# A change to a kernel

A Trainium2 kernel in raw Bass. Each change is traced through the code before it is run; then its result is given, and at the end why.

## The inputs

From the reference program:

~~~python
kernel_name = 'mk_vit_tower_d2_tok_img1024_r4_205bd2'
~~~

The reference program's inputs, by name, type and shape:

~~~text
x: float32 [16, 3, 96, 96]
L0_tok_W_lin: float32 [256, 768]
L0_tok_b_lin: float32 [256]
L0_tok_class_token: float32 [1, 1, 256]
L0_tok_position_embeddings: float32 [1, 37, 256]
L0_attn_Wq: float32 [256, 256]
L0_attn_Wk: float32 [256, 256]
L0_attn_Wv: float32 [256, 256]
L0_attn_Wo: float32 [256, 256]
L0_ffn_w_freq_real: float32 [256, 256]
L0_ffn_w_freq_imag: float32 [256, 256]
L0_ffn_bias: float32 [256]
L1_attn_in_proj_w: float32 [1024, 256]
L1_attn_conv_w: float32 [512, 64, 4]
L1_attn_conv_b: float32 [512]
L1_attn_ln_g: float32 [512]
L1_attn_ln_b: float32 [512]
L1_attn_fc_w: float32 [256, 512]
L1_attn_fc_b: float32 [256]
L1_attn_cproj_w: float32 [512, 256]
L1_attn_cproj_b: float32 [512]
L1_attn_out_w: float32 [256, 512]
L1_ffn_Wr: float32 [256, 16]
L1_ffn_br: float32 [16]
L1_ffn_W1: float32 [16, 256, 1024]
L1_ffn_b1: float32 [16, 1024]
L1_ffn_W2: float32 [16, 1024, 256]
L1_ffn_b2: float32 [16, 256]
~~~

## The kernel

This version passes the check below. Parts that the changes do not touch are left out, as marked.

~~~python
import numpy as np
import concourse.bass as bass
from concourse import mybir
from contextlib import ExitStack
F32 = mybir.dt.float32
BF16 = mybir.dt.bfloat16
I32 = mybir.dt.int32
ALU = mybir.AluOpType
ACT = mybir.ActivationFunctionType
AX = mybir.AxisListType
P = 128
IMAGES = 16
SEQ = 37
TOKENS = IMAGES * SEQ
HALF = TOKENS // 2
D = 256
DB = D // P
PATCH = 768
PB = PATCH // P
HEADS = 16
HD = D // HEADS
HPB = HEADS // DB
INNER = 512
IB = INNER // P
TAPS = 4
PADSEQ = SEQ + TAPS - 1
EPS = 1e-5
EXPERTS = 16
# ... lines 29 to 34 left out
ROWS = [P, P, P, P, TOKENS - 4 * P]
RT = len(ROWS)
WCOLS = DB * HIDDEN + HB * D + HB
RING = 4
ATT = [(h * HALF + o, n) for h in range(2) for o, n in ((0, 111), (111, 111), (222, 74))]
UNITS = [(t, b) for t in range(len(ATT)) for b in range(4)]
# ... lines 41 to 53 left out
def _vcolumns():
    at = 0
    for name, n in (("ffn_bias", DB), ("conv_b", IB), ("ln_g", IB), ("ln_b", IB), ("fc_b", DB),
                    ("cproj_b", IB)):
        VEC[name] = (at, n)
        at += n
# ... lines 60 to 93 stand in the diff
VBANKS = ABANKS = 3
def vit_tower_kernel(nc, patches, spec_w, spec_c, tok_w, tok_add, tok_sel, attn_w, consts, vecs,
                     inproj_w, conv_w, fc_w, cproj_w, out_w, router_w, router_b, experts, b2,
                     out):
    ctx = ExitStack()
    with ctx:
        def sb(name, shape, dt=F32):
            return ctx.enter_context(nc.sbuf_tensor(name, shape, dt))
# ... lines 102 to 114 left out
        tokw, inw, convw, fcw, cprojw = parts
        convw = convw.rearrange("p (m t) n -> p m t n", t=TAPS)
        xsT = late[:, 0:(TILES + AHEAD) * D].rearrange("p (j k n) -> p j k n", k=DB, n=P)
        tokadd = sb("tokadd", [SEQ + 2, D])
        toksel = sb("toksel", [SEQ + 2, HALF])
        attnm = sb("attnm", [P, 6 * DB * D])
        attnw = attnm[:, :].rearrange("p (x k n) -> p x k n", x=6, k=DB)
        outw = sb("outw", [P, IB, D])
# ... lines 123 to 127 left out
        xpatch = patchm[:, :].rearrange("p (k n) -> p k n", k=PB)
# ... lines 129 to 131 left out
        res = patchm[:, 0:IB * TOKENS].rearrange("p (k n) -> p k n", k=IB)
        base = patchm[:, 0:RT * D].rearrange("p (t c) -> p t c", t=RT)
        xrow = patchm[:, RT * D:2 * RT * D].rearrange("p (t c) -> p t c", t=RT)
        vals = spec[0:AW, 0:len(ATT) * HEADS // 2 * PAIRW].rearrange("p (t a n) -> p t a n", t=len(ATT), n=PAIRW)
        gate = spec[:, 0:IB * TOKENS].rearrange("p (k n) -> p k n", k=IB)
        hn = gate
# ... lines 138 to 140 left out
        sq = keym[:, :].rearrange("p (h k n) -> p h k n", h=2, k=IB)
        kheads = wexp[:, 1:4, :].rearrange("p u c -> p (u c)")[:, 0:HEADS * TOKENS].rearrange(
            "p (m e n) -> p m e n", m=DB, e=HPB)
        hid = keym[:, 0:HB * P].rearrange("p (m n) -> p m n", m=HB)
        hpad = attnm[:, 0:IB * IMAGES * PADSEQ].rearrange("p (k i s) -> p k i s", k=IB, i=IMAGES)
        hT = sb("hT", [P, DB, TOKENS])
        xn = sb("xn", [P, DB, TOKENS])
        fcs = xn
        cen = sb("cen", [P, IB, TOKENS])
        qT = cen[:, 0:2, :]
        oT = cen[:, 2:4, :]
        std = sb("std", [P, 2, HALF])
        rstd = sb("rstd", [P, 2, HALF])
# ... lines 154 to 160 stand in the diff
        maskb = sb("maskb", [AW, 4, AW], BF16)
        smax = sb("smax", [AW, 3, 4])
        psums = sb("psums", [AW, 2, 4])
        rden = sb("rden", [AW, 2, 4])
        prob = sb("prob", [P, RT, EXPERTS])
        rtmp = sb("rtmp", [P, RT, EXPERTS])
        pick = sb("pick", [P, 2, RT, EXPERTS])
        both = sb("both", [P, RT, EXPERTS])
        gates = sb("gates", [P, RT, EXPERTS])
        slotv = sb("slotv", [P, RT, EXPERTS])
# ... lines 171 to 182 left out
        def c(name, rows=P):
            at, n = CONST[name]
            return cst[0:rows, at:at + n]
        def vcol(name, m):
            at, _ = VEC[name]
            return vec[:, at + m:at + m + 1]
# ... lines 189 to 195 left out
        const_in, spec_in, tok_in, attn_in, rest_in = (
            sem(n) for n in ("const_in", "spec_in", "tok_in", "attn_in", "rest_in"))
        v_full, v_read = sem("v_full"), sem("v_read")
        a_full, a_read = sem("a_full"), sem("a_read")
        squared = sem("squared")
        xn_ready = sem("xn_ready")
        k_rotated = sem("k_rotated")
        k_split = sem("k_split")
        eps_ready = sem("eps_ready")
        vals_zero = sem("vals_zero")
        hpad_zero = sem("hpad_zero")
        zeros_ready = sem("zeros_ready")
        bf16_consts = sem("bf16_consts")
        q_ready = sem("q_ready")
# ... lines 210 to 213 left out
        o_ready = sem("o_ready")
        dve_step = sem("dve_step")
# ... lines 216 to 239 left out
        def _(sp):
# ... lines 241 to 250 left out
            sp.dma_start(convw, conv_w).then_inc(rest_in, 16)
            sp.dma_start(fcw, fc_w).then_inc(rest_in, 16)
            sp.dma_start(cprojw, cproj_w).then_inc(rest_in, 16)
            sp.dma_start(outw[:, :, :], out_w).then_inc(rest_in, 16)
            sp.dma_start(routerw[:, :, :], router_w).then_inc(rest_in, 16)
            sp.dma_start(routerb[:, :], router_b).then_inc(rest_in, 16)
            sp.dma_start(b2s[:, :], b2).then_inc(rest_in, 16)
            for e in range(RING):
                if e == 1:
                    sp.wait_ge(v_full, VNUM["score", len(UNITS) - 1] + 1)
                sp.dma_start(wexp[:, e, :], experts[e]).then_inc(w_in[e], 16)
            sp.wait_ge(zeros_ready, 1)
            sp.dma_start(slot_rows.rearrange("(t p) c -> p t c", p=P),
                         zeros.unsqueeze(1).to_broadcast([P, SLOTS // P, D])).then_inc(y_out, 16)
            sp.wait_ge(scattered, 2 * RT * 16)
# ... lines 266 to 269 left out
            def expert(e, u, following):
                first, end = tiles_of(sp, e)
# ... lines 272 to 286 left out
            for t in range(RT):
                sp.wait_ge(final, t + 1)
                sp.dma_start(out[t * P:t * P + ROWS[t], :], base[0:ROWS[t], t, :]).then_inc(stored, 16)
            sp.wait_ge(stored, 16 * RT)
        @block.gpsimd
        def _(pool):
# ... lines 293 to 306 stand in the diff
                pool.wait_ge(a_read, ANUM["xrow", t] + 1)
                for k in range(2):
                    nc.gpsimd.indirect_dma_start(
                        out=slot_rows, out_offset=bass.IndirectOffsetOnAxis(slot[0:ROWS[t], k, t:t + 1], 0),
                        in_=xrow[0:ROWS[t], t, :], in_offset=None).then_inc(scattered, 16)
# ... lines 312 to 322 left out
            pool.wait_ge(gathered, 32 * RT)
            pool.wait_ge(stored, 16 * RT)
        @block.tensor
        def _(pe):
            order = {"v": 0, "a": 0}
            def fill(key):
                if key in VNUM:
                    n = VNUM[key]
                    assert n == order["v"], (key, n, order)
                    order["v"] += 1
                    if n >= VBANKS:
                        pe.wait_ge(v_read, n - VBANKS + 1)
                    return vb(key)
                n = ANUM[key]
                assert n == order["a"], (key, n, order)
                order["a"] += 1
                if n >= ABANKS:
                    pe.wait_ge(a_read, n - ABANKS + 1)
                return ab(key)
            def linear(key, dst, lhs, rhs, more=None):
                pairs = list(zip(lhs, rhs)) + (more or [])
                for k, (l, r) in enumerate(pairs):
                    mm = nc.tensor.matmul(dst, l, r, start=k == 0, stop=k == len(pairs) - 1)
                mm.then_inc(v_full if key in VNUM else a_full, 1)
# ... lines 347 to 363 stand in the diff
            for part in range(2):
                for j in range(DB):
                    b = fill(("spec_a", part, j))
                    js = slice(j * P, (j + 1) * P)
                    first, second = ((wr, co), (wi, si)) if part == 0 else ((wi, co), (wr, ns))
# ... lines 369 to 391 stand in the diff
                for m in range(DB):
                    ms = slice(m * P, (m + 1) * P)
                    for x in ("q", "k"):
                        for r in range(2):
                            w = attnw[:, 2 * (x == "k") + r]
# ... lines 397 to 413 stand in the diff
                    m, e = four // 2, 4 * (four % 2)
                    nc.tensor.matmul(b[0:n, 0:4 * n].rearrange("p (a q) -> p a q", a=4), qT[:, m, c0:c0 + n],
                                     kheads[:, m, e:e + 4, c0:c0 + n],
                                     start=False, stop=True).then_inc(v_full, 1)
                if 0 <= u - 3 < len(UNITS):
                    w = u - 3
                    n = ATT[UNITS[w][0]][1]
                    b = fill(("pt", w))
                    pe.wait_ge(probs_normal, w + 1)
                    for a in range(4):
                        mm = nc.tensor.transpose(b[0:n, a * n:(a + 1) * n], pr[0:n, w % 4, a * n:(a + 1) * n],
                                                 ident[0:n, 0:n])
                    mm.then_inc(a_full, 1)
                if 0 <= u - 4 < len(UNITS):
                    w = u - 4
                    t, four = UNITS[w]
                    n = ATT[t][1]
                    pe.wait_ge(a_read, ANUM["pt", w] + 1)
                    if four == 0 and t >= 2:
                        pe.wait_ge(o_ready, t - 1)
                    for a in range(4):
                        pair, odd = 2 * four + a // 2, a % 2
                        m, at = pair // 4, 32 * (pair % 4)
                        mm = nc.tensor.matmul(obank[t % 2][at:at + 32, m * n:(m + 1) * n],
                                              vals[0:n, t, pair, odd * HD:odd * HD + 2 * HD],
# ... lines 439 to 477 stand in the diff
                for k in range(DB):
                    nc.tensor.matmul(b[0:ROWS[t], t * EXPERTS:(t + 1) * EXPERTS], xn[:, k, ts],
# ... lines 480 to 492 stand in the diff
                for s in range(t + 1):
                    nc.tensor.matmul(b[:, t * EXPERTS:(t + 1) * EXPERTS],
                                     c("tri") if s == t else c("ones"),
                                     both[:, s, :], start=s == 0, stop=s == t)
            for t in range(RT):
                mm = nc.tensor.matmul(b[0:EXPERTS, RT * EXPERTS:RT * EXPERTS + 1], both[:, t, :],
                                      c("ones")[:, 0:1], start=t == 0, stop=t == RT - 1)
            mm.then_inc(v_full, 1)
# ... lines 501 to 503 left out
            for g in range(2):
                b = fill(("gt", g))
                for t in ((0, 1, 2, 3), (4,))[g]:
                    mm = nc.tensor.transpose(b[0:EXPERTS, (t % 4) * P:(t % 4 + 1) * P], gates[:, t, :], ident)
                mm.then_inc(v_full, 1)
            for t in range(RT):
                b = fill(("b2", t))
                pe.wait_ge(v_read, VNUM["gt", t // 4] + 1)
                linear(("b2", t), b[0:ROWS[t], 0:D], [gT[:, t * P:t * P + ROWS[t]]], [b2s[:, :]])
            pe.wait_ge(v_read, len(VJOBS))
            pe.wait_ge(a_read, len(AJOBS))
            def turn(rows, j):
                for k in range(DB):
                    mm = nc.tensor.transpose(xs_bank[:, k * P:(k + 1) * P], rows[:, k * P:(k + 1) * P], ident)
                mm.then_inc(xs_turned, 1)
# ... lines 519 to 524 left out
            with pe.Fori(0, EXPERTS // RING) as g:
                for u in range(RING):
# ... lines 527 to 529 left out
                    with pe.Fori(first, end) as j:
                        pe.wait_ge(w_in[u], g * 16 + 16)
                        pe.wait_ge(xs_copied, j + 1)
                        for up_bank, full, m0 in ((up_bank_a, up_a, 0), (up_bank_b, up_b, 4)):
                            for i in range(4):
                                m = m0 + i
                                for k in range(DB):
                                    mm = nc.tensor.matmul(
# ... lines 538 to 540 left out
                            mm.then_inc(full, 1)
# ... lines 542 to 545 left out
                        for m in range(HB):
                            if m == HB // 2:
                                pe.wait_ge(relu_b, j + 1)
                            mm = nc.tensor.matmul(y_bank[:, 0:D], hid[:, m, :], w2[:, m, :],
                                                  start=m == 0, stop=m == HB - 1)
                        mm.then_inc(down, 1)
        @block.scalar
        def _(act):
            def take(key):
                act.wait_ge(a_full, ANUM[key] + 1)
# ... lines 556 to 586 stand in the diff
                values = b[0:n, 0:D].rearrange("p (a x d) -> p a x d", x=2, d=HD)
                nc.scalar.activation(vals[0:n, t, :, 0:HD], values[:, :, 0, :], ACT.Copy)
                nc.scalar.activation(vals[0:n, t, :, 2 * HD:3 * HD], values[:, :, 1, :], ACT.Copy).then_inc(a_read, 1)
            for u in range(len(UNITS) + 4):
                if u < len(UNITS):
                    n = ATT[UNITS[u][0]][1]
                    act.wait_ge(v_read, VNUM["score", u] + 1)
                    if u >= 4:
                        act.wait_ge(a_full, ANUM["pt", u - 4] + 1)
                    nc.scalar.activation(pr[0:n, u % 4, 0:4 * n], sc[0:n, u % 2, 0:4 * n], ACT.Exp,
                                         scale=HD ** -0.5).then_inc(probs_ready, 1)
                if 0 <= u - 3 < len(UNITS):
                    w = u - 3
                    n = ATT[UNITS[w][0]][1]
                    b = take(("pt", w))
# ... lines 602 to 607 stand in the diff
                    act.wait_ge(pv_done, u - 3)
# ... lines 609 to 633 stand in the diff
                    b1 = wexp[:, u, WCOLS - HB:WCOLS]
                    first, end = tiles_of(act, g * RING + u)
                    with act.Fori(first, end) as j:
                        act.wait_ge(up_a, j + 1)
                        for i in range(4):
                            r = nc.scalar.activation(hid[:, i, :], up_bank_a[:, i * P:(i + 1) * P], ACT.Relu,
                                                     bias=b1[:, i:i + 1])
# ... lines 641 to 643 left out
                        nc.scalar.activation(ysb[:, :], y_bank[:, 0:D], ACT.Copy).then_inc(y_ready, 1)
        @block.vector
        def _(dve):
            steps = [0]
            def then(ins):
                steps[0] += 1
                ins.then_inc(dve_step, 1)
                dve.wait_ge(dve_step, steps[0])
            def take(key):
                dve.wait_ge(v_full, VNUM[key] + 1)
# ... lines 654 to 677 stand in the diff
            nc.vector.tensor_copy(identb[:, :], c("ident")).then_inc(bf16_consts, 1)
            nc.vector.tensor_copy(maskb[:, :, :], c("attmask", AW).unsqueeze(1).to_broadcast([AW, 4, AW])
                                  ).then_inc(bf16_consts, 1)
            for part in range(2):
# ... lines 682 to 691 stand in the diff
                        if x == "k":
                            dve.wait_ge(q_ready, 2 * h + m + 1)
                        elif 2 * h + m:
                            dve.wait_ge(k_rotated, 2 * h + m)
                        for r, (tmp, table) in enumerate(((rot1, "cos"), (rot2, "sin"))):
                            b = take((x, h, m, r))
                            nc.vector.tensor_tensor(
                                tmp[:, :].rearrange("p (i s) -> p i s", s=SEQ),
                                b[:, 0:HALF].rearrange("p (i s) -> p i s", s=SEQ),
                                c(table).unsqueeze(1).to_broadcast([P, 8, SEQ]), ALU.mult).then_inc(v_read, 1)
                        dve.wait_ge(v_read, VNUM[x, h, m, 1] + 1)
                        if x == "q":
# ... lines 704 to 712 stand in the diff
                    n = ATT[UNITS[u][0]][1]
                    b = take(("score", u))
                    s4 = b[0:n, 0:4 * n].rearrange("p (a q) -> p a q", a=4)
                    then(nc.vector.tensor_reduce(smax[0:n, u % 3, :], s4, AX.X, ALU.max))
                    if u >= 2:
                        dve.wait_ge(probs_ready, u - 1)
                    nc.vector.tensor_tensor(sc[0:n, u % 2, 0:4 * n].rearrange("p (a q) -> p a q", a=4), s4,
                                            smax[0:n, u % 3, :].unsqueeze(2).to_broadcast([n, 4, n]), ALU.subtract
                                            ).then_inc(v_read, 1)
                if u >= 1:
                    w = u - 1
                    n = ATT[UNITS[w][0]][1]
                    dve.wait_ge(probs_ready, w + 1)
                    then(nc.vector.tensor_reduce(
                        psums[0:n, w % 2, :], pr[0:n, w % 4, 0:4 * n].rearrange("p (a q) -> p a q", a=4), AX.X, ALU.add))
# ... lines 728 to 771 stand in the diff
            def over_tiles(x):
                return x.unsqueeze(1).to_broadcast(wide)
            pb, tmp, iota = prob[:, :, :], rtmp[:, :, :], over_tiles(c("iota16"))
            b = take(("logits",))
            nc.vector.tensor_copy(prob[:, 0:4, :], b[:, 0:4 * EXPERTS].rearrange("p (t e) -> p t e", t=4))
            nc.vector.tensor_copy(prob[0:ROWS[4], 4, :], b[0:ROWS[4], 4 * EXPERTS:5 * EXPERTS]).then_inc(v_read, 1)
            dve.wait_ge(v_read, VNUM["logits",] + 1)
            then(nc.vector.tensor_reduce(red[:, 0, :], pb, AX.X, ALU.max))
            nc.vector.tensor_tensor(pb, pb, each(red[:, 0, :]), ALU.subtract).then_inc(shifted, 1)
# ... lines 781 to 784 left out
            src = pb
            for k in range(2):
# ... lines 787 to 791 left out
                if k == 0:
                    then(nc.vector.scalar_tensor_tensor(out=tmp, in0=pick[:, 0, :, :], scalar=-4.0, in1=pb,
                                                        op0=ALU.mult, op1=ALU.add))
                    src = tmp
            then(nc.vector.tensor_tensor(both[:, :, :], pick[:, 0, :, :], pick[:, 1, :, :], ALU.add))
            nc.vector.tensor_tensor(both[:, :, :], both[:, :, :], each(c("valid")), ALU.mult).then_inc(picked, 1)
# ... lines 798 to 802 left out
            nc.vector.tensor_copy(count[:, :], b[0:EXPERTS, RT * EXPERTS:RT * EXPERTS + 1]).then_inc(v_read, 1)
            dve.wait_ge(v_read, VNUM["pos",] + 1)
# ... lines 805 to 945 left out
~~~

## The check

Each version is built for the chip and then run in the instruction-level simulator with its race detector on. The run must end, and the outputs must be finite and agree with the reference within bounds. A version can fail by a data race, a semaphore race, a deadlock, NaN or inf, wrong values, a read of memory that it has not written, or a refusal by the build. The simulator fills memory that was never written with NaN and refuses most reads of bytes that still belong to an earlier tile.

## Change 1, to the kernel above

~~~diff
--- before.py
+++ after.py
@@ -60,34 +60,31 @@
     return at
 NVEC = _vcolumns()
 def _jobs():
-    v, a = [], []
-    v += [("spec_a", part, j) for part in range(2) for j in range(DB)]
-    v += [("spec_m", d) for d in range(DB)]
-    a += [("tok", h, m) for h in range(2) for m in range(DB)]
-    def norm(n):
-        a.extend([("var", n, 0), ("var", n, 1)])
-        return [("mean", n, 0), ("mean", n, 1)]
-    v += norm(0)
+    def each(name, h, blocks):
+        return [(name, h, m) for m in range(blocks)]
+    v = [("spec_a", part, j) for part in range(2) for j in range(DB)]
+    v += [("mean", 0, 0), ("mean", 0, 1)] + [("spec_m", d) for d in range(DB)]
     v += [(x, h, m, r) for h in range(2) for m in range(DB) for x in ("q", "k") for r in range(2)]
-    a += [("v", t) for t in range(len(ATT))]
     v += [("score", u) for u in range(len(UNITS))]
-    a += [("pt", u) for u in range(len(UNITS))]
-    v += [("wo", h, m) for h in range(2) for m in range(DB)]
-    v += norm(1)
-    v += [("ffn", h, m) for h in range(2) for m in range(DB)]
-    v += norm(2)
-    v += [("inh", h, m) for h in range(2) for m in range(IB)]
-    a += [("gate", h, m) for h in range(2) for m in range(IB)]
-    v += [("conv", h, m) for h in range(2) for m in range(IB)]
-    v += norm(3)
-    a += [("fc", h, m) for h in range(2) for m in range(DB)]
-    v += [("cproj", h, m) for h in range(2) for m in range(IB)]
-    v += [("out", h, m) for h in range(2) for m in range(DB)]
-    v += norm(4)
+    v += each("wo", 0, DB) + [("mean", 1, 0)] + each("ffn", 0, DB)
+    v += [("wo", 1, 0), ("mean", 2, 0), ("wo", 1, 1), ("mean", 1, 1)] + each("inh", 0, IB)
+    v += each("ffn", 1, DB) + [("mean", 2, 1)] + each("inh", 1, IB)
+    v += each("conv", 0, IB) + [("conv", 1, 0), ("mean", 3, 0)] + each("conv", 1, IB)[1:] + [("mean", 3, 1)]
+    v += each("cproj", 0, IB) + each("out", 0, DB) + [("mean", 4, 0)]
+    v += each("cproj", 1, IB) + each("out", 1, DB) + [("mean", 4, 1)]
     v += [("logits",), ("pos",), ("offset",), ("gt", 0), ("gt", 1)]
     v += [("b2", t) for t in range(RT)]
-    a += [("xrow", t) for t in range(RT)] + [("hrow", t) for t in range(RT)]
+    a = each("tok", 0, DB) + each("tok", 1, DB) + [("var", 0, 0), ("var", 0, 1)]
+    a += [("v", t) for t in range(len(ATT))]
+    a += [("pt", u) for u in range(len(UNITS))]
+    a += [("var", 1, 0), ("var", 2, 0), ("var", 1, 1)] + each("gate", 0, IB)
+    a += [("var", 2, 1)] + each("gate", 1, IB) + [("var", 3, 0)] + each("fc", 0, DB)
+    a += [("var", 3, 1)] + each("fc", 1, DB) + [("var", 4, 0)]
+    a += [("hrow", 0), ("hrow", 1), ("var", 4, 1)] + [("hrow", t) for t in range(2, RT)]
+    a += [("xrow", t) for t in range(RT)]
     return v, a
+NORMS = [(0, 0), (0, 1), (1, 0), (2, 0), (1, 1), (2, 1), (3, 0), (3, 1), (4, 0), (4, 1)]
+NORMALISED = [(0, 0), (0, 1), (2, 0), (2, 1), (3, 0), (3, 1), (4, 0), (4, 1)]
 VJOBS, AJOBS = _jobs()
 VNUM = {k: n for n, k in enumerate(VJOBS)}
 ANUM = {k: n for n, k in enumerate(AJOBS)}
@@ -154,7 +151,7 @@
         eps = sb("eps", [P, 1])
         spa = sb("spa", [P, 2, DB, D])
         specm = sb("specm", [P, DB, D])
-        kr = sb("kr", [P, HALF])
+        kr = sb("kr", [P, DB, HALF])
         rot1 = sb("rot1", [P, HALF])
         rot2 = sb("rot2", [P, HALF])
         identb = sb("identb", [P, P], BF16)
@@ -293,14 +290,14 @@
             nc.gpsimd.memset(eps[:, :], EPS).then_inc(eps_ready, 1)
             pool.wait_ge(v_full, VNUM["spec_m", 1] + 1)
             nc.gpsimd.memset(vals, 0.0).then_inc(vals_zero, 1)
+            pool.wait_ge(a_full, ANUM["v", len(ATT) - 1] + 1)
+            nc.gpsimd.memset(hpad, 0.0).then_inc(hpad_zero, 1)
             for u in range(len(UNITS)):
                 n = ATT[UNITS[u][0]][1]
                 pool.wait_ge(sums_ready, u + 1)
                 p4 = pr[0:n, u % 4, 0:4 * n].rearrange("p (a q) -> p a q", a=4)
                 nc.gpsimd.tensor_tensor(p4, p4, rden[0:n, u % 2, :].unsqueeze(2).to_broadcast([n, 4, n]), ALU.mult
                                         ).then_inc(probs_normal, 1)
-            pool.wait_ge(v_full, VNUM["wo", 1, 1] + 1)
-            nc.gpsimd.memset(hpad, 0.0).then_inc(hpad_zero, 1)
             pool.wait_ge(slots_ready, 1)
             pool.wait_ge(y_out, 16)
             for t in range(RT):
@@ -347,17 +344,23 @@
             def cols(h):
                 return slice(h * HALF, (h + 1) * HALF)
             ident, means = c("ident"), c("means")
-            def norm_sums(n, src, blocks, ready):
-                for h in range(2):
-                    ready(h)
-                    b = fill(("mean", n, h))
-                    linear(("mean", n, h), b[:, 0:HALF], [means] * blocks,
-                           [src[:, k, cols(h)] for k in range(blocks)])
-                for h in range(2):
-                    b = fill(("var", n, h))
-                    pe.wait_ge(squared, 2 * n + h + 1)
-                    linear(("var", n, h), b[:, 0:HALF], [means] * blocks,
-                           [sq[:, h, k, :] for k in range(blocks)])
+            def mean(n, h, src, blocks):
+                linear(("mean", n, h), fill(("mean", n, h))[:, 0:HALF], [means] * blocks,
+                       [src[:, k, cols(h)] for k in range(blocks)])
+            def var(n, h, blocks):
+                b = fill(("var", n, h))
+                pe.wait_ge(squared, NORMS.index((n, h)) + 1)
+                linear(("var", n, h), b[:, 0:HALF], [means] * blocks, [sq[:, h, k, :] for k in range(blocks)])
+            def read_out(*key):
+                if key in VNUM:
+                    pe.wait_ge(v_read, VNUM[key] + 1)
+                else:
+                    pe.wait_ge(a_read, ANUM[key] + 1)
+            def dense(name, h, blocks, w, src, depth, first=0):
+                for m in blocks:
+                    linear((name, h, m), fill((name, h, m))[:, 0:HALF],
+                           [w[:, k, first + m * P:first + (m + 1) * P] for k in range(depth)],
+                           [src[:, k, cols(h)] for k in range(depth)])
             pe.wait_ge(spec_in, 32)
             wr, wi = specw[:, 0], specw[:, 1]
             co, si, ns = specc[:, 0], specc[:, 1], specc[:, 2]
@@ -369,23 +372,33 @@
                     linear(("spec_a", part, j), b[:, 0:D],
                            [w[:, k, js] for w, _ in (first, second) for k in range(DB)],
                            [f[:, k, :] for _, f in (first, second) for k in range(DB)])
-            pe.wait_ge(v_read, VNUM["spec_a", 1, 1] + 1)
-            for d in range(DB):
+            def spec_m(d):
                 b = fill(("spec_m", d))
                 ds = slice(d * P, (d + 1) * P)
                 linear(("spec_m", d), b[:, 0:D],
                        [spa[:, part, k, ds] for part in range(2) for k in range(DB)],
                        [f[:, k, :] for f in (co, ns) for k in range(DB)])
             pe.wait_ge(tok_in, 64)
-            for h in range(2):
-                for m in range(DB):
-                    b = fill(("tok", h, m))
-                    ms = slice(m * P, (m + 1) * P)
-                    linear(("tok", h, m), b[:, 0:HALF], [tokw[:, k, ms] for k in range(PB)],
-                           [xpatch[:, k, cols(h)] for k in range(PB)],
-                           [(tokadd[:, ms], toksel[:, :])])
+            def tok(h, m):
+                b = fill(("tok", h, m))
+                ms = slice(m * P, (m + 1) * P)
+                linear(("tok", h, m), b[:, 0:HALF], [tokw[:, k, ms] for k in range(PB)],
+                       [xpatch[:, k, cols(h)] for k in range(PB)],
+                       [(tokadd[:, ms], toksel[:, :])])
+            tok(0, 0)
+            tok(0, 1)
+            tok(1, 0)
             pe.wait_ge(const_in, 16)
-            norm_sums(0, hT, DB, lambda h: pe.wait_ge(a_read, ANUM["tok", h, 1] + 1))
+            read_out("tok", 0, 1)
+            mean(0, 0, hT, DB)
+            tok(1, 1)
+            var(0, 0, DB)
+            read_out("tok", 1, 1)
+            mean(0, 1, hT, DB)
+            read_out("spec_a", 1, 1)
+            spec_m(0)
+            var(0, 1, DB)
+            spec_m(1)
             pe.wait_ge(attn_in, 16)
             for h in range(2):
                 pe.wait_ge(xn_ready, h + 1)
@@ -397,17 +410,18 @@
                             b = fill((x, h, m, r))
                             linear((x, h, m, r), b[:, 0:HALF], [w[:, k, ms] for k in range(DB)],
                                    [xn[:, k, cols(h)] for k in range(DB)])
-            for t, (c0, n) in enumerate(ATT):
-                b = fill(("v", t))
-                linear(("v", t), b[0:n, 0:D], [xn[:, k, c0:c0 + n] for k in range(DB)],
-                       [attnw[:, 4, k, :] for k in range(DB)])
+                for t in range(3 * h, 3 * h + 3):
+                    c0, n = ATT[t]
+                    linear(("v", t), fill(("v", t))[0:n, 0:D], [xn[:, k, c0:c0 + n] for k in range(DB)],
+                           [attnw[:, 4, k, :] for k in range(DB)])
             pe.wait_ge(bf16_consts, 2)
-            pe.wait_ge(k_split, 4)
-            pe.wait_ge(q_ready, 4)
             for u in range(len(UNITS) + 4):
                 if u < len(UNITS):
                     t, four = UNITS[u]
                     c0, n = ATT[t]
+                    if four == 0 and t in (0, 3):
+                        pe.wait_ge(k_split, 2 + 2 * (t // 3))
+                        pe.wait_ge(q_ready, 2 + 2 * (t // 3))
                     b = fill(("score", u))
                     nc.tensor.matmul(b[0:n, 0:4 * n].rearrange("p (a q) -> p a q", a=4), identb[0:n, 0:n],
                                      maskb[0:n, :, 0:n], start=True, stop=False)
@@ -439,39 +453,84 @@
                                               prT[0:n, w % 2, a * n:(a + 1) * n],
                                               start=not odd, stop=bool(odd))
                     mm.then_inc(pv_done, 1)
-            def halves(name, blocks, w, src, depth, ready):
-                for h in range(2):
-                    ready(h)
-                    for m in range(blocks):
-                        b = fill((name, h, m))
-                        linear((name, h, m), b[:, 0:HALF], [w[:, k, m * P:(m + 1) * P] for k in range(depth)],
-                               [src[:, k, cols(h)] for k in range(depth)])
-            halves("wo", DB, attnw[:, 5], oT, DB, lambda h: pe.wait_ge(o_ready, 3 * h + 3))
-            norm_sums(1, hT, DB, lambda h: pe.wait_ge(v_read, VNUM["wo", h, 1] + 1))
-            halves("ffn", DB, specm[:, :, :], xn, DB, lambda h: pe.wait_ge(xn_ready, 2 + h + 1))
-            norm_sums(2, hT, DB, lambda h: pe.wait_ge(v_read, VNUM["ffn", h, 1] + 1))
+                if u == len(UNITS):
+                    dense("wo", 0, range(DB), attnw[:, 5], oT, DB)
+                elif u == len(UNITS) + 1:
+                    read_out("wo", 0, 1)
+                    mean(1, 0, hT, DB)
+                elif u == len(UNITS) + 2:
+                    var(1, 0, DB)
+                elif u == len(UNITS) + 3:
+                    dense("ffn", 0, range(DB), specm[:, :, :], cen, DB)
+            pe.wait_ge(o_ready, 6)
+            dense("wo", 1, [0], attnw[:, 5], oT, DB)
+            read_out("ffn", 0, 1)
+            mean(2, 0, hT, DB)
+            dense("wo", 1, [1], attnw[:, 5], oT, DB)
+            read_out("wo", 1, 1)
+            mean(1, 1, hT, DB)
+            var(2, 0, DB)
             pe.wait_ge(rest_in, 9 * 16)
-            for h in range(2):
-                pe.wait_ge(xn_ready, 4 + h + 1)
-                for part, name in enumerate(("inh", "gate")):
-                    for m in range(IB):
-                        b = fill((name, h, m))
-                        linear((name, h, m), b[:, 0:HALF],
-                               [inw[:, k, part * INNER + m * P:part * INNER + (m + 1) * P] for k in range(DB)],
-                               [xn[:, k, cols(h)] for k in range(DB)])
-            for h in range(2):
-                for m in range(IB):
-                    b = fill(("conv", h, m))
-                    pe.wait_ge(v_read, VNUM["inh", h, m] + 1)
-                    linear(("conv", h, m), b[:, 0:HALF].rearrange("p (i s) -> p i s", s=SEQ),
-                           [convw[:, m, tap, :] for tap in range(TAPS)],
-                           [hpad[:, m, 8 * h:8 * h + 8, tap:tap + SEQ] for tap in range(TAPS)])
-            norm_sums(3, res, IB, lambda h: pe.wait_ge(v_read, VNUM["conv", h, 3] + 1))
-            halves("fc", DB, fcw, hn, IB, lambda h: pe.wait_ge(xn_ready, 6 + h + 1))
-            halves("cproj", IB, cprojw, fcs, DB, lambda h: pe.wait_ge(a_read, ANUM["fc", h, 1] + 1))
-            halves("out", DB, outw, cen, IB, lambda h: pe.wait_ge(v_read, VNUM["cproj", h, 3] + 1))
-            norm_sums(4, hT, DB, lambda h: pe.wait_ge(v_read, VNUM["out", h, 1] + 1))
-            pe.wait_ge(xn_ready, 10)
+            dense("inh", 0, [0, 1, 2], inw, cen, DB)
+            var(1, 1, DB)
+            dense("inh", 0, [3], inw, cen, DB)
+            dense("ffn", 1, range(DB), specm[:, :, :], cen, DB)
+            pe.wait_ge(xn_ready, NORMALISED.index((2, 0)) + 1)
+            dense("gate", 0, [0, 1], inw, xn, DB, INNER)
+            read_out("ffn", 1, 1)
+            mean(2, 1, hT, DB)
+            dense("gate", 0, [2, 3], inw, xn, DB, INNER)
+            var(2, 1, DB)
+            dense("inh", 1, range(IB), inw, cen, DB)
+            pe.wait_ge(xn_ready, NORMALISED.index((2, 1)) + 1)
+            dense("gate", 1, range(IB), inw, xn, DB, INNER)
+            def conv(h, m):
+                read_out("inh", h, m)
+                linear(("conv", h, m), fill(("conv", h, m))[:, 0:HALF].rearrange("p (i s) -> p i s", s=SEQ),
+                       [convw[:, m, tap, :] for tap in range(TAPS)],
+                       [hpad[:, m, 8 * h:8 * h + 8, tap:tap + SEQ] for tap in range(TAPS)])
+            for m in range(IB):
+                conv(0, m)
+            conv(1, 0)
+            read_out("conv", 0, 3)
+            mean(3, 0, res, IB)
+            conv(1, 1)
+            conv(1, 2)
+            var(3, 0, IB)
+            conv(1, 3)
+            read_out("conv", 1, 3)
+            mean(3, 1, res, IB)
+            pe.wait_ge(xn_ready, NORMALISED.index((3, 0)) + 1)
+            dense("fc", 0, range(DB), fcw, hn, IB)
+            var(3, 1, IB)
+            read_out("fc", 0, 1)
+            dense("cproj", 0, range(IB), cprojw, fcs, DB)
+            read_out("cproj", 0, 3)
+            dense("out", 0, range(DB), outw, cen, IB)
+            pe.wait_ge(xn_ready, NORMALISED.index((3, 1)) + 1)
+            dense("fc", 1, [0], fcw, hn, IB)
+            read_out("out", 0, 1)
+            mean(4, 0, hT, DB)
+            dense("fc", 1, [1], fcw, hn, IB)
+            var(4, 0, DB)
+            read_out("fc", 1, 1)
+            dense("cproj", 1, range(IB), cprojw, fcs, DB)
+            read_out("cproj", 1, 3)
+            dense("out", 1, range(DB), outw, cen, IB)
+            def rows(name, src, t):
+                b = fill((name, t))
+                for m in range(DB):
+                    mm = nc.tensor.transpose(b[0:ROWS[t], m * P:(m + 1) * P],
+                                             src[:, m, t * P:t * P + ROWS[t]], ident)
+                mm.then_inc(a_full, 1)
+            rows("hrow", hT, 0)
+            read_out("out", 1, 1)
+            mean(4, 1, hT, DB)
+            rows("hrow", hT, 1)
+            var(4, 1, DB)
+            for t in range(2, RT):
+                rows("hrow", hT, t)
+            pe.wait_ge(xn_ready, len(NORMALISED))
             b = fill(("logits",))
             for t in range(RT):
                 ts = slice(t * P, t * P + ROWS[t])
@@ -480,13 +539,8 @@
                                      routerw[:, k, :], start=k == 0, stop=False)
                 mm = nc.tensor.matmul(b[0:ROWS[t], t * EXPERTS:(t + 1) * EXPERTS], c("ones", 1)[:, 0:ROWS[t]], routerb[:, :], start=False, stop=True)
             mm.then_inc(v_full, 1)
-            for name, src in (("xrow", xn), ("hrow", hT)):
-                for t in range(RT):
-                    b = fill((name, t))
-                    for m in range(DB):
-                        mm = nc.tensor.transpose(b[0:ROWS[t], m * P:(m + 1) * P],
-                                                 src[:, m, t * P:t * P + ROWS[t]], ident)
-                    mm.then_inc(a_full, 1)
+            for t in range(RT):
+                rows("xrow", xn, t)
             pe.wait_ge(picked, 1)
             b = fill(("pos",))
             for t in range(RT):
@@ -556,31 +610,43 @@
                 return ab(key)
             def cols(h):
                 return slice(h * HALF, (h + 1) * HALF)
-            def squares(n, blocks):
-                for h in range(2):
-                    act.wait_ge(v_read, VNUM["mean", n, h] + 1)
-                    nc.scalar.activation(sq[:, h, 0:blocks, :], cen[:, 0:blocks, cols(h)], ACT.Square
-                                         ).then_inc(squared, 1)
-                for h in range(2):
-                    b = take(("var", n, h))
-                    if n:
-                        act.wait_ge(xn_ready, 2 * n - 1 + h)
-                    nc.scalar.activation(std[:, h, :], b[:, 0:HALF], ACT.Sqrt, bias=eps[:, :],
-                                         scale=D / (blocks * P)).then_inc(a_read, 1)
+            def square(n, h, blocks):
+                act.wait_ge(v_read, VNUM["mean", n, h] + 1)
+                nc.scalar.activation(sq[:, h, 0:blocks, :], cen[:, 0:blocks, cols(h)], ACT.Square
+                                     ).then_inc(squared, 1)
+            def deviation(n, h, blocks):
+                nc.scalar.activation(std[:, h, :], take(("var", n, h))[:, 0:HALF], ACT.Sqrt, bias=eps[:, :],
+                                     scale=D / (blocks * P)).then_inc(a_read, 1)
+            def gates_of(h):
+                for m in range(IB):
+                    nc.scalar.activation(gate[:, m, cols(h)], take(("gate", h, m))[:, 0:HALF], ACT.Silu
+                                         ).then_inc(a_read, 1)
+            def fc_of(h):
+                for m in range(DB):
+                    nc.scalar.activation(fcs[:, m, cols(h)], take(("fc", h, m))[:, 0:HALF], ACT.Silu,
+                                         bias=vcol("fc_b", m)).then_inc(a_read, 1)
+            def rows(name, dst, t):
+                nc.scalar.activation(dst[0:ROWS[t], t, :], take((name, t))[0:ROWS[t], 0:D], ACT.Copy
+                                     ).then_inc(a_read, 1)
             for h in range(2):
                 for m in range(DB):
                     b = take(("tok", h, m))
                     nc.scalar.activation(hT[:, m, cols(h)], b[:, 0:HALF], ACT.Copy).then_inc(a_read, 1)
             act.wait_ge(eps_ready, 1)
-            squares(0, DB)
+            square(0, 0, DB)
+            deviation(0, 0, DB)
+            square(0, 1, DB)
+            deviation(0, 1, DB)
             act.wait_ge(const_in, 16)
-            for h in range(2):
-                for m in range(DB):
-                    act.wait_ge(k_rotated, 2 * h + m + 1)
-                    for e in range(HPB):
-                        kk = nc.scalar.activation(kheads[:, m, e, cols(h)], kr[:, :], ACT.Copy,
-                                                  scale=c("headmask")[:, e:e + 1])
+            def split_keys(h, m, heads):
+                act.wait_ge(k_rotated, 2 * h + m + 1)
+                for e in heads:
+                    kk = nc.scalar.activation(kheads[:, m, e, cols(h)], kr[:, m, :], ACT.Copy,
+                                              scale=c("headmask")[:, e:e + 1])
+                if e == HPB - 1:
                     kk.then_inc(k_split, 1)
+            for m in range(DB):
+                split_keys(0, m, range(HPB))
             act.wait_ge(vals_zero, 1)
             for t, (c0, n) in enumerate(ATT):
                 b = take(("v", t))
@@ -602,6 +668,8 @@
                     if w >= 2:
                         act.wait_ge(pv_done, w - 1)
                     nc.scalar.activation(prT[0:n, w % 2, 0:4 * n], b[0:n, 0:4 * n], ACT.Copy).then_inc(a_read, 1)
+                if u < DB * HPB // 2:
+                    split_keys(1, 2 * u // HPB, range(2 * u % HPB, 2 * u % HPB + 2))
                 if 0 <= u - 4 < len(UNITS) and UNITS[u - 4][1] == 3:
                     t = UNITS[u - 4][0]
                     c0, n = ATT[t]
@@ -609,25 +677,36 @@
                     nc.scalar.activation(oT[:, :, c0:c0 + n],
                                          obank[t % 2][:, 0:2 * n].rearrange("p (m n) -> p m n", m=2),
                                          ACT.Copy).then_inc(o_ready, 1)
-            squares(1, DB)
-            squares(2, DB)
-            for h in range(2):
-                for m in range(IB):
-                    b = take(("gate", h, m))
-                    nc.scalar.activation(gate[:, m, cols(h)], b[:, 0:HALF], ACT.Silu).then_inc(a_read, 1)
-            squares(3, IB)
-            for h in range(2):
-                for m in range(DB):
-                    b = take(("fc", h, m))
-                    nc.scalar.activation(fcs[:, m, cols(h)], b[:, 0:HALF], ACT.Silu, bias=vcol("fc_b", m)
-                                         ).then_inc(a_read, 1)
-            squares(4, DB)
+                if u == len(UNITS) + 1:
+                    square(1, 0, DB)
+                elif u == len(UNITS) + 2:
+                    deviation(1, 0, DB)
+            square(2, 0, DB)
+            deviation(2, 0, DB)
+            square(1, 1, DB)
+            deviation(1, 1, DB)
+            gates_of(0)
+            square(2, 1, DB)
+            deviation(2, 1, DB)
+            gates_of(1)
+            square(3, 0, IB)
+            deviation(3, 0, IB)
+            fc_of(0)
+            square(3, 1, IB)
+            deviation(3, 1, IB)
+            fc_of(1)
+            square(4, 0, DB)
+            deviation(4, 0, DB)
+            rows("hrow", base, 0)
+            rows("hrow", base, 1)
+            square(4, 1, DB)
+            deviation(4, 1, DB)
+            for t in range(2, RT):
+                rows("hrow", base, t)
             act.wait_ge(shifted, 1)
             nc.scalar.activation(rtmp[:, :, :], prob[:, :, :], ACT.Exp).then_inc(exped, 1)
-            for name, dst in (("xrow", xrow), ("hrow", base)):
-                for t in range(RT):
-                    b = take((name, t))
-                    nc.scalar.activation(dst[0:ROWS[t], t, :], b[0:ROWS[t], 0:D], ACT.Copy).then_inc(a_read, 1)
+            for t in range(RT):
+                rows("xrow", xrow, t)
             act.wait_ge(slots_ready, 1)
             with act.Fori(0, EXPERTS // RING) as g:
                 for u in range(RING):
@@ -654,24 +733,23 @@
                 return vb(key)
             def cols(h):
                 return slice(h * HALF, (h + 1) * HALF)
-            def norm(n, x, blocks, dst):
-                share = D / (blocks * P)
-                for h in range(2):
-                    b = take(("mean", n, h))
-                    nc.vector.scalar_tensor_tensor(
-                        out=cen[:, 0:blocks, cols(h)], in0=b[:, 0:HALF].unsqueeze(1).to_broadcast([P, blocks, HALF]),
-                        scalar=-share, in1=x[:, :, cols(h)], op0=ALU.mult, op1=ALU.add).then_inc(v_read, 1)
-                for h in range(2):
-                    dve.wait_ge(a_read, ANUM["var", n, h] + 1)
-                    then(nc.vector.reciprocal(rstd[:, h, :], std[:, h, :]))
-                    r = nc.vector.tensor_tensor(dst[:, :, cols(h)], cen[:, 0:blocks, cols(h)],
-                                                rstd[:, h, :].unsqueeze(1).to_broadcast([P, blocks, HALF]), ALU.mult)
-                    if blocks == IB:
-                        then(r)
-                        for m in range(blocks):
-                            r = nc.vector.tensor_scalar(dst[:, m, cols(h)], dst[:, m, cols(h)], vcol("ln_g", m),
-                                                        vcol("ln_b", m), ALU.mult, ALU.add)
-                    r.then_inc(xn_ready, 1)
+            def centre(n, h, x, blocks):
+                b = take(("mean", n, h))
+                nc.vector.scalar_tensor_tensor(
+                    out=cen[:, 0:blocks, cols(h)], in0=b[:, 0:HALF].unsqueeze(1).to_broadcast([P, blocks, HALF]),
+                    scalar=-D / (blocks * P), in1=x[:, :, cols(h)], op0=ALU.mult, op1=ALU.add).then_inc(v_read, 1)
+            def inverse(n, h):
+                dve.wait_ge(a_read, ANUM["var", n, h] + 1)
+                then(nc.vector.reciprocal(rstd[:, h, :], std[:, h, :]))
+            def normalise(n, h, blocks, dst):
+                r = nc.vector.tensor_tensor(dst[:, :, cols(h)], cen[:, 0:blocks, cols(h)],
+                                            rstd[:, h, :].unsqueeze(1).to_broadcast([P, blocks, HALF]), ALU.mult)
+                if blocks == IB:
+                    then(r)
+                    for m in range(blocks):
+                        r = nc.vector.tensor_scalar(dst[:, m, cols(h)], dst[:, m, cols(h)], vcol("ln_g", m),
+                                                    vcol("ln_b", m), ALU.mult, ALU.add)
+                r.then_inc(xn_ready, 1)
             nc.vector.memset(zeros, 0.0).then_inc(zeros_ready, 1)
             then(nc.vector.memset(prob[:, :, :], 0.0))
             dve.wait_ge(const_in, 16)
@@ -682,10 +760,13 @@
                 for j in range(DB):
                     b = take(("spec_a", part, j))
                     nc.vector.tensor_copy(spa[:, part, j, :], b[:, 0:D]).then_inc(v_read, 1)
+            centre(0, 0, hT, DB)
+            centre(0, 1, hT, DB)
             for d in range(DB):
                 b = take(("spec_m", d))
                 nc.vector.tensor_scalar(specm[:, d, :], b[:, 0:D], 1.0 / D, None, ALU.mult).then_inc(v_read, 1)
-            norm(0, hT, DB, xn)
+                inverse(0, d)
+                normalise(0, d, DB, xn)
             for h in range(2):
                 for m in range(DB):
                     for x in ("q", "k"):
@@ -704,9 +785,9 @@
                             nc.vector.tensor_tensor(qT[:, m, cols(h)], rot1[:, :], rot2[:, :], ALU.add
                                                     ).then_inc(q_ready, 1)
                         else:
-                            if 2 * h + m:
-                                dve.wait_ge(k_split, 2 * h + m)
-                            nc.vector.tensor_tensor(kr[:, :], rot1[:, :], rot2[:, :], ALU.add
+                            if h:
+                                dve.wait_ge(k_split, m + 1)
+                            nc.vector.tensor_tensor(kr[:, m, :], rot1[:, :], rot2[:, :], ALU.add
                                                     ).then_inc(k_rotated, 1)
             for u in range(len(UNITS) + 1):
                 if u < len(UNITS):
@@ -728,44 +809,81 @@
                     if w >= 2:
                         dve.wait_ge(probs_normal, w - 1)
                     nc.vector.reciprocal(rden[0:n, w % 2, :], psums[0:n, w % 2, :]).then_inc(sums_ready, 1)
-            def add_to_stream(name, bias):
-                for h in range(2):
-                    for m in range(DB):
-                        b = take((name, h, m))
-                        if bias is None:
-                            r = nc.vector.tensor_tensor(hT[:, m, cols(h)], b[:, 0:HALF], hT[:, m, cols(h)], ALU.add)
-                        else:
-                            r = nc.vector.scalar_tensor_tensor(
-                                out=hT[:, m, cols(h)], in0=b[:, 0:HALF], scalar=vcol(bias, m),
-                                in1=hT[:, m, cols(h)], op0=ALU.add, op1=ALU.add)
-                        r.then_inc(v_read, 1)
-            add_to_stream("wo", None)
-            norm(1, hT, DB, xn)
-            dve.wait_ge(rest_in, 9 * 16)
-            add_to_stream("ffn", "ffn_bias")
-            norm(2, hT, DB, xn)
-            dve.wait_ge(hpad_zero, 1)
-            for h in range(2):
+            def add_to_stream(name, h, m):
+                b = take((name, h, m))
+                nc.vector.tensor_tensor(hT[:, m, cols(h)], b[:, 0:HALF], hT[:, m, cols(h)], ALU.add
+                                        ).then_inc(v_read, 1)
+            def ffn(h):
+                for m in range(DB):
+                    b = take(("ffn", h, m))
+                    divided = (rot1, rot2)[m]
+                    then(nc.vector.tensor_tensor(divided[:, :], b[:, 0:HALF], rstd[:, h, :], ALU.mult))
+                    nc.vector.scalar_tensor_tensor(
+                        out=hT[:, m, cols(h)], in0=divided[:, :], scalar=vcol("ffn_bias", m),
+                        in1=hT[:, m, cols(h)], op0=ALU.add, op1=ALU.add).then_inc(v_read, 1)
+            def inh(h):
                 for m in range(IB):
                     b = take(("inh", h, m))
-                    nc.vector.tensor_copy(hpad[:, m, 8 * h:8 * h + 8, TAPS - 1:PADSEQ],
-                                          b[:, 0:HALF].rearrange("p (i s) -> p i s", s=SEQ)).then_inc(v_read, 1)
-            for h in range(2):
-                for m in range(IB):
-                    b = take(("conv", h, m))
-                    dve.wait_ge(a_read, ANUM["gate", h, m] + 1)
-                    nc.vector.scalar_tensor_tensor(out=res[:, m, cols(h)], in0=b[:, 0:HALF], scalar=vcol("conv_b", m),
-                                                   in1=gate[:, m, cols(h)], op0=ALU.add, op1=ALU.mult
-                                                   ).then_inc(v_read, 1)
-            norm(3, res, IB, hn)
-            for h in range(2):
+                    nc.vector.tensor_tensor(hpad[:, m, 8 * h:8 * h + 8, TAPS - 1:PADSEQ],
+                                            b[:, 0:HALF].rearrange("p (i s) -> p i s", s=SEQ),
+                                            rstd[:, h, :].rearrange("p (i s) -> p i s", s=SEQ), ALU.mult
+                                            ).then_inc(v_read, 1)
+            def conv(h, m):
+                b = take(("conv", h, m))
+                dve.wait_ge(a_read, ANUM["gate", h, m] + 1)
+                nc.vector.scalar_tensor_tensor(out=res[:, m, cols(h)], in0=b[:, 0:HALF], scalar=vcol("conv_b", m),
+                                               in1=gate[:, m, cols(h)], op0=ALU.add, op1=ALU.mult
+                                               ).then_inc(v_read, 1)
+            def cproj(h):
                 for m in range(IB):
                     b = take(("cproj", h, m))
                     nc.vector.scalar_tensor_tensor(out=cen[:, m, cols(h)], in0=b[:, 0:HALF], scalar=vcol("cproj_b", m),
                                                    in1=res[:, m, cols(h)], op0=ALU.add, op1=ALU.add
                                                    ).then_inc(v_read, 1)
-            add_to_stream("out", None)
-            norm(4, hT, DB, xn)
+            dve.wait_ge(rest_in, 9 * 16)
+            add_to_stream("wo", 0, 0)
+            add_to_stream("wo", 0, 1)
+            centre(1, 0, hT, DB)
+            inverse(1, 0)
+            ffn(0)
+            add_to_stream("wo", 1, 0)
+            centre(2, 0, hT, DB)
+            add_to_stream("wo", 1, 1)
+            centre(1, 1, hT, DB)
+            inverse(2, 0)
+            dve.wait_ge(hpad_zero, 1)
+            inh(0)
+            normalise(2, 0, DB, xn)
+            inverse(1, 1)
+            ffn(1)
+            centre(2, 1, hT, DB)
+            inverse(2, 1)
+            normalise(2, 1, DB, xn)
+            inh(1)
+            for m in range(IB):
+                conv(0, m)
+            conv(1, 0)
+            centre(3, 0, res, IB)
+            conv(1, 1)
+            inverse(3, 0)
+            conv(1, 2)
+            normalise(3, 0, IB, hn)
+            conv(1, 3)
+            centre(3, 1, res, IB)
+            inverse(3, 1)
+            normalise(3, 1, IB, hn)
+            cproj(0)
+            add_to_stream("out", 0, 0)
+            add_to_stream("out", 0, 1)
+            centre(4, 0, hT, DB)
+            inverse(4, 0)
+            normalise(4, 0, DB, xn)
+            cproj(1)
+            add_to_stream("out", 1, 0)
+            add_to_stream("out", 1, 1)
+            centre(4, 1, hT, DB)
+            inverse(4, 1)
+            normalise(4, 1, DB, xn)
             wide = [P, RT, EXPERTS]
             def each(x):
                 return x.unsqueeze(2).to_broadcast(wide)
~~~

### Trace

1. Hunks in order.
- `_jobs`: new orders of the v and a bank rings, plus `NORMS` and `NORMALISED`.
- `kr` becomes [P, DB, HALF], 1184 more bytes per partition.
- Pool: the `hpad` memset moves before the softmax loop, behind a_full of ("v", 5).
- PE head: `mean`, `var`, `read_out`, `dense`; tok, mean, var and spec_m interleave; v tiles follow each half.
- Score loop: per-half waits on `k_split` and `q_ready`; wo 0, mean/var (1,0) and ffn 0 enter the tail.
- PE tail: all later layers interleave by half; hrow precedes xrow.
- ACT: `square`, `deviation`, `split_keys`, no `xn_ready` wait; base rows move earlier.
- DVE: `centre`, `inverse`, `normalise`; ffn and inh read `cen` products and multiply by `rstd`; rot1/rot2 are reused.

2. Ring order. PE v fills: spec_a 0..3, mean00, mean01, spec_m0, spec_m1, q/k, scores, wo00, wo01, mean10, ffn00, ffn01, wo10, mean20, wo11, mean11, inh0 x4, ffn1 x2, mean21, inh1 x4, conv0 x4, conv10, mean30, conv11..13, mean31, cproj0, out0, mean40, cproj1, out1, mean41. Up to mean41 this equals `v`, and DVE takes the same order. The a fills: tok x4, var00, var01, v0..5, pt0..23, var10, var20, var11, gate0 x4, var21, gate1 x4, var30, fc0, var31, fc1, var40, hrow0, hrow1, var41, hrow2..4, xrow. At u=26, pt 23 is filled before var10. The ACT order matches, and no assert fires.

3. Start-up deadlock? var(0,0) needs squared 1; ACT squares after copying tok(1,1), which PE issued already. `centre(0,1)` needs mean01, issued after `read_out("tok", 1, 1)`. DVE's `inverse(0, 0)` follows spec_m0, and spec_m1 is issued after var(0,1), which needs only squared 2. PE waits `xn_ready` 1 afterwards. It moves.

4. Can the hpad memset destroy live weights? `hpad` covers 4·16·40 = 2560 columns of attnm; slot x starts at 512x, so `attnw[:, 5]` starts at 2560 and is untouched. Slots 0..4 have their last reader in ("v", 5), behind all q/k matmuls; matmuls complete in program order. `pool.wait_ge(a_full, ANUM["v", len(ATT) - 1] + 1)` covers them. v3 needs a_read of v0, ACT needs `vals_zero`, and Pool gives that before this wait. Closed.

5. Keys. DVE in half 1 waits `k_split` m+1 before overwriting `kr[:, m]`; ACT gives 1 and 2 before the v copies. Half 1 splitting runs at u=0..7: u=0 heads 0,1 of m=0; u=3 heads 6,7 and k_split=3; u=7 heads 6,7 of m=1 and k_split=4. PE waits for 4 at u=12. ACT's u=7 needs score 7, pt 4 and pv 3, all issued by PE's u=7. Scores of t=0..2 read columns 0..295, while ACT writes 296..591. No cycle and no overlap.

6. Loop tail. Does wo 0 at u=24 see oT of half 0? At u=24, w=20, t=5, four=0, so PE waited `o_ready` ≥ 4. Yes. DVE's last loop trip needs probs_ready 24 (ACT u=23), then it adds wo 0. ACT at u=25 copies pt 22 and waits for centre(1,0); PE issued mean10 at u=25. At u=26 PE issues pt 23 and pv 22, then var10 with squared 3 = NORMS.index + 1. ACT takes pt 23 needing pv_done 22, then var10. At u=27 pv 23 precedes ffn 0 and ACT stores oT for o_ready 6. No cycle.

7. `cen` shares qT (blocks 0:2) and oT (2:4). centre(1,0) writes blocks 0:2 after mean10, behind every score. centre(2,0) writes half 0 after mean20, issued behind ffn 0's reads. centre(1,1) and centre(2,1) leave oT alone; mean21 stands behind ffn 1. PE's ffn 0 read follows centre(1,0) through squared 3; inh 0 follows squared 4; ffn 1 follows squared 5 in var(1,1); inh 1 follows squared 6. centre(3,h) writes four blocks after all wo and inh matmuls. cproj(0) overwrites after normalise(3,0), through PE's `xn_ready` wait; cproj(1) likewise.

8. Is `std` overwritten too early without the dropped wait? deviation(2,0) follows square(2,0), which waits for centre(2,0), after inverse(1,0) on DVE, whose `then` waits for completion. deviation(2,1) follows centre(2,1), after inverse(1,1). The pairs (2,h)/(3,h) and (3,h)/(4,h) have the same shape. `sq[:, h]` is rewritten only after ACT took the previous var of that half. `rstd`: ffn(0) reads it under `then` before inverse(2,0); inh(0) and normalise(2,0) precede inverse(3,0) through the mean chain. rot1 in ffn(1) follows its ffn(0) reader through mean20.

9. Mathematics. `rstd` is per token and equal on every partition; W·(cen·rstd) = (W·cen)·rstd, since the contraction is over channels. The ffn bias is added after the multiply; inh had no bias. The causal taps read hpad after scaling, so token mixing sees normalised values. Gate still reads normalised xn. Scale and share are unchanged.

10. inh03's fill waits for the read of inh00; DVE first needs inverse(2,0) and `hpad_zero`, both upstream. gate 0 waits xn_ready 3, given after inh(0). read_out("ffn",1,1) needs inverse(1,1), var11 already issued. var21 needs ACT past gates_of(0), whose matmuls are issued. mean31 needs the read of conv13, after normalise(3,0), whose var30 precedes conv13. cproj03 needs DVE past normalise(3,1), whose var31 was issued after fc 0. var40 needs ACT past fc_of(1), and fc11 precedes it. No cycle.

11. Aliases at the end. gate/hn over vals: gates_of(0) comes after pv_done 24. normalise(3,0) writes hn half 0 after conv(0,·) read it; `conv(1, 2)` and `conv(1, 3)` use half 1. fcs = xn half 0 is written after gate 0 was taken; normalise(4,0) follows cproj 0. base over res: hrow 1 writes patchm 256..511, across res block 0 half 1. Its PE transpose stands behind `read_out("cproj", 1, 3)`, the last reads of res. hrow 0 and 1 read tokens 0..255 of hT, half 0, finished by read_out("out",0,1); hrow 2 crosses over, behind read_out("out",1,1).

12. xrow comes after logits; ACT waits `shifted`, and the first three fills need only hrow reads. Pool waits by name on ("xrow", t). xrow lies in patchm 1280..2559, dead by then.

13. Legality: the new `tensor_tensor` forms have one PSUM input and SBUF outputs, which the Trainium skill's PSUM page permits on VectorE. No new DVE scalar reads PSUM. Unseen: the declarations of keym, pr, sc and prT, so whether `square(1, 0)` at u=25 shares bytes with live probabilities cannot be read; the SBUF total cannot be formed either.

14. Weighing. No printed line gives a fault. The riskiest accesses are the early base rows over res, closed by `read_out("cproj", 1, 3)`, and the early hpad memset, closed by the ("v", 5) wait together with slot 5 starting at column 2560. The forecast is a pass, with residual risk in hidden aliases.

Verdict before the run: it passes the check (chance of passing: 80 in 100).

### Result

The version passed the check.

## Why change 1 passed

A near version failed with a data race:

~~~text
RaceCondition: Single-core race (core 0)
WRITE(rot1) without proper synchronization with prior op READ(rot1) which is DVE instruction #142, but this WRITE is only synchronized with DVE instructions through #141.
Prior Instruction I-2734 : DVE TensorScalarPtr wait:S[dve_step]>=53 out=[dt.float32@hT_set:[[1184, 128], [1, 296]]] in=[dt.float32@rot1_set:[[296, 128], [1, 296]], dt.float32@vec_set:[[20, 128], [1, 1]], dt.float32@hT_set:[[1184, 128], [1, 296]]] op0=AluOpType.add reverse0=False op1=AluOpType.add reverse1=False apply_transpose=False is_tensor_scalar_addr=False is_scalar_tensor_tensor=True is_tensor_tensor_scan=False negate_second_output=False  update:S[v_read]++1
[cut]
~~~

From that version to this one:

~~~diff
--- before.py
+++ after.py
@@ -817,7 +817,8 @@
                 for m in range(DB):
                     b = take(("ffn", h, m))
-                    then(nc.vector.tensor_tensor(rot1[:, :], b[:, 0:HALF], rstd[:, h, :], ALU.mult))
+                    divided = (rot1, rot2)[m]
+                    then(nc.vector.tensor_tensor(divided[:, :], b[:, 0:HALF], rstd[:, h, :], ALU.mult))
                     nc.vector.scalar_tensor_tensor(
-                        out=hT[:, m, cols(h)], in0=rot1[:, :], scalar=vcol("ffn_bias", m),
+                        out=hT[:, m, cols(h)], in0=divided[:, :], scalar=vcol("ffn_bias", m),
                         in1=hT[:, m, cols(h)], op0=ALU.add, op1=ALU.add).then_inc(v_read, 1)
             def inh(h):
~~~

The tightest place is the scratch buffer in `ffn(h)`. Each block writes it under `then`, but the `scalar_tensor_tensor` that reads it only increments `v_read`, and nothing makes DVE wait for that before the next block's write. `divided = (rot1, rot2)[m]` sends m=1 to `rot2`, so it never rewrites what the m=0 reader may still hold.

The near version used `rot1` for both. Its message names the reader as DVE #142: `hT` out, `rot1` in, after `dve_step` 53. The printed `then` calls give 1 (`prob` memset), 2 (`inverse(0, d)`), 48 (24 score maxima, 24 sums), 1 (`inverse(1, 0)`), 1 (`ffn(0)` m=0), which is 53. The prior operation is thus m=0 of `ffn(0)`. The racing write is likely the m=1 product, synchronized only through #141. The message supplies the rule: a same-engine overwrite on DVE needs a wait or an explicit drain that reaches the earlier reader.

Reuse across calls is covered. `then` on the m=1 product reaches the m=0 reader. `then` in `inverse(2, 0)` reaches the m=1 reader before `ffn(1)`. Score-loop `then` calls cover the last rotary reads.

On a chip. No chip run of this version is shown, and a pass in the simulator leaves that open.

The trace in hindsight. The forecast was right. The decisive risk was only half examined: step 8 settles "rot1 in ffn(1) follows its ffn(0) reader through mean20", which is true, yet it leaves untested the m=0 reader against the m=1 product inside one call, and every reuse of `rot2`. Step 1 had listed the reuse. Steps 4 to 7, 10 and 11 recount correctly, including the 2560-column edge of `hpad`, `k_split` 4 by u=12 and the `base` rows over `res`. Step 13 rested on left-out declarations; the pass settles its doubt about the SBUF total and, for the simulator, the one about `keym` aliases.

To carry over. When a rewrite adds a loop that stages values in a reused scratch buffer, check the last reader of one trip against the first write of the next on the same engine, not only the reuse between calls; a wait on the producer does not cover its consumer.
